# A change to a kernel

A Trainium2 kernel in raw Bass. Each change is traced through the code before it is run; then its result is given, and at the end why.

## The inputs

From the reference program:

~~~python
kernel_name = 'mk_seq_preln_d1_jaxref_r4_45ac32'
~~~

The reference program's inputs, by name, type and shape:

~~~text
L0_attn_x: float32 [2, 2048, 256]
L0_attn_W_B: float32 [16, 256]
L0_attn_W_C: float32 [16, 256]
L0_attn_W_dt1: float32 [64, 256]
L0_attn_W_dt2: float32 [256, 64]
L0_attn_b_dt2: float32 [256]
L0_attn_log_A: float32 [256, 16]
L0_attn_D_skip: float32 [256]
L0_ffn_Wr: float32 [256, 8]
L0_ffn_br: float32 [8]
L0_ffn_W1: float32 [8, 256, 1024]
L0_ffn_b1: float32 [8, 1024]
L0_ffn_W2: float32 [8, 1024, 256]
L0_ffn_b2: float32 [8, 256]
~~~

## The kernel

This version passes the check below. Parts that the changes do not touch are left out, as marked.

~~~python
from contextlib import ExitStack
from itertools import accumulate
import numpy as np
import concourse.bass as bass
from concourse import mybir
F32 = mybir.dt.float32
BF16 = mybir.dt.bfloat16
U32 = mybir.dt.uint32
ALU = mybir.AluOpType
ACT = mybir.ActivationFunctionType
AX = mybir.AxisListType
P = 128
B, T, D = 2, 2048, 256
N = 16
R = 64
E, H = 8, 1024
ROWS = B * T
TC = 512
NC = T // TC
NQ = B * NC
TI = TC // P
# ... lines 22 to 29 stand in the diff
KEPT = [m // N % NC < NC - 1 for m in range(N * NQ)]
# ... lines 31 to 38 stand in the diff
HEAD = 12
LEVELS = BATCHES[0][1] * TI
# ... lines 41 to 47 stand in the diff
for _name, _w in SMALL.items():
    OFF[_name] = (_at, _at + _w)
    _at += _w
SW = _at
FIRST = ("xn0", "xn1", "bcd", "dt2_0", "brow", "dt2_1", "vlast")
# ... lines 53 to 56 left out
def hops(q):
    if q + 1 < NQ:
        at = {1: ("cbt", q), 3: ("xn0", q + 1), 4: ("xn1", q + 1), 5: ("bcd", q + 1), 6: ("brow", q + 1),
              7: ("dt2_0", q + 1), 10: ("dt2_1", q + 1), 13: ("u01", q), 14: ("u23", q), 15: ("vlast", q + 1)}
        if q:
            at |= {8: ("xnr0", q - 1), 9: ("xnr1", q - 1), 11: ("route", q - 1)}
        if q == BATCHES[0][1] + 1:
            at |= {0: ("rank", BATCHES[0][1] - 1)}
    else:
        at = {1: ("cbt", q), 3: ("u01", q), 4: ("u23", q), 6: ("lists", 0), 8: ("xnr0", q - 1), 9: ("xnr1", q - 1),
              10: ("route", q - 1), 13: ("turn", 0), 15: ("rank", 6)}
    return at
TAIL = LATE
HOP, BANK, BEFORE, READ = {}, {}, {}, {}
_read = {"free": 0, "freev": 0}
_on = [None, None, None]
for _hop in ([(name, 0) for name in FIRST] + [x for q in range(NQ) for _, x in sorted(hops(q).items())]
# ... lines 74 to 86 left out
    elif _name == "rank":
        READ[_hop] = ("slot", [b for _, b in BATCHES].index(_q + 1) + 1)
    else:
        _by = "freev" if _name in ("u01", "u23") else "free"
        _read[_by] += 1
        READ[_hop] = (_by, _read[_by])
# ... lines 93 to 98 stand in the diff
    return POOL_BEFORE[max(g, 0)]
def vector_before(g):
    return max(g, 0) - pool_before(g)
# ... lines 102 to 113 left out
def build(nc, x, small, w1, w2, b2, out):
    with ExitStack() as ctx:
        def sb(name, shape, dt=F32):
            return ctx.enter_context(nc.sbuf_tensor(name, shape, dt))
        def ps(name, shape):
            return ctx.enter_context(nc.psum_tensor(name, shape, F32))
        def sem(name):
            return ctx.enter_context(nc.semaphore(name))
        xrows = x.rearrange("b t d -> (b t) d")
        outrows = out.rearrange("b t d -> (b t) d")
        token_rows = nc.dram_tensor("token_rows", [ROWS, 2 * D], F32, kind="Internal").ap()
        lists = nc.dram_tensor("lists", [E * ROWS, 1], F32, kind="Internal").ap()
        c_rows = nc.dram_tensor("c_rows", [2, N, TC], F32, kind="Internal").ap()
        sm = sb("sm", [P, SW])
        def col(name, a=0, b=None):
            lo, hi = OFF[name]
            return sm[:, lo + a:(hi if b is None else lo + b)]
        ident = col("ident")
        w1_sb = sb("w1_sb", [P, KD, E * H])
        w2_sb = sb("w2_sb", [P, E * KH * D])
        b2_sb = sb("b2_sb", [P, E * D])
        negA = sb("negA", [P, KD * N])
        invA = sb("invA", [P, KD * N])
        table_of_u = col("skip")
        tri_bf = sb("tri_bf", [P, P], BF16)
        ones_bf = sb("ones_bf", [P, P], BF16)
        def x_ahead(q):
# ... lines 141 to 147 stand in the diff
        HB, HC, AT, CT = 0, NH, NH + NHC, NH + NHC + NA
        A = [ring(AT + i) for i in range(NA)]
        hb = [ring(HB + i) for i in range(NH)]
        hc = [ring(HC + i) for i in range(NHC)]
        RINGS = (E * KH * D - ring_at) // TC
        CbX = sb("CbX", [P, (CT + NB - RINGS) * TC])
        Cb = [ring(CT + i) if CT + i < RINGS else CbX[:, (CT + i - RINGS) * TC:(CT + i - RINGS + 1) * TC]
              for i in range(NB)]
        def hb_of(g):
            return hb[pool_before(g) % NH]
        def last_of_pair(m):
            a = ring_at + pool_before(KD * m) % NH * TC
# ... lines 160 to 167 stand in the diff
        vlast = [sb(f"vlast{b}", [P, KD * N]) for b in range(B)]
        xins = [sb(f"xin{b}", [P, TI * D]) for b in range(B)]
        xin = [xins[b][:, :].rearrange("p (i d) -> p i d", d=D) for b in range(B)]
        xnTs = sb("xnT", [P, KD * TC])
        xnT = [xnTs[:, h * TC:(h + 1) * TC] for h in range(KD)]
        tail = sb("tail", [P, TI * D])
        dts = [sb(f"dt{b}", [P, KD * TC]) for b in range(B)]
        mag = sb("mag", [P, KD * TC])
        bcds = sb("bcd", [P, TC])
        bcd = bcds[0:CBD + 1, :]
        hlast = [sb(f"hlast{b}", [P, ITEMS]) for b in range(B)]
        z = [sb(f"z{h}", [P, TC]) for h in range(KD)]
        cbt = z[0][0:N + 1, :]
        row = sb("row", [P, TI, 2 * D])
        xnrTs = sb("xnrT", [P, KD * TC])
        xnrT = [xnrTs[:, h * TC:(h + 1) * TC] for h in range(KD)]
# ... lines 184 to 200 left out
        runs = [stx[:, 0:E * (LEVELS + 1)]] + [sb(f"run{a}", [P, E * ((b - a) * TI + 1)])[:, :]
                                               for a, b in BATCHES[1:]]
# ... lines 203 to 207 left out
        yo = [CbX[:, i * D:(i + 1) * D] for i in range(4)]
        mrow = [bcds[:, :], mag[:, 0:2 * D], mag[:, 2 * D:4 * D], Csbs[:, H:H + 2 * D]]
# ... lines 210 to 212 left out
        cum = col("tri", 0, E + 1)
        ntile = col("tri", 16, 16 + E)
        ntok = col("tri", 24, 24 + E)
        early = col("tri", 120, 120 + E)
        red = col("tri", 32, 33)
        zeros = tail[:, 0:BAND]
        big = tail[:, 0:TC]
        big2 = tail[:, TC:2 * TC]
        tile_e = col("tri", 40, 40 + MT)
        tile_c = col("tri", 80, 80 + MT)
# ... lines 223 to 227 left out
        WW = ps("WW", [P, NW * 512])
        bank = [WW[:, i * 512:(i + 1) * 512] for i in range(NW)]
        misc = [ps(f"misc{i}", [P, 512]) for i in range(2)]
# ... lines 231 to 238 stand in the diff
        yps = misc
        s_small = sem("small_loaded")
        s_w = sem("w1_loaded")
# ... lines 242 to 262 left out
        s_C = [sem(f"C_spread{i}") for i in range(NB)]
        s_pab = sem("softplus_abs")
        s_pm = sem("softplus_log")
        s_pms = sem("softplus_exp")
        s_dt = sem("dt_ready")
        s_cb = sem("cb_rows_ready")
        s_skip = sem("u_table_ready")
        s_R = sem("band_ready")
        s_wv = sem("w_ready")
        s_a = sem("a_ready")
        s_h = sem("h_ready")
        s_hl = sem("h_last_kept")
        s_hlv = sem("h_last_kept_by_vector")
        s_hc = sem("hC_ready")
        s_Cs = sem("C_copied")
# ... lines 278 to 315 left out
        def _(eng):
            def load_x(q):
                eng.dma_start(xin[q % 2], xrows[q * TC:(q + 1) * TC, :].rearrange("(i p) d -> p i d", p=P))\
                   .then_inc(s_x, 16)
            def store_rows(q):
                eng.wait_ge(s_xn2, q + 1)
                eng.dma_start(token_rows[q * TC:(q + 1) * TC, :].rearrange("(i p) d -> p i d", p=P),
# ... lines 323 to 326 left out
                wait_read(eng, "bcd", q)
                eng.dma_start(c_rows[q % 2], bcd[0:N, :]).then_inc(s_crow, 16)
            def spread_C(m):
# ... lines 330 to 337 stand in the diff
                for n in range(N):
                    spread_C(N * q + n)
                    if n == 4 and 0 < q and q + 1 < NQ:
                        eng.wait_ge(s_wv, ITEMS * q)
# ... lines 342 to 349 left out
                    if 0 <= N * q + n - NB < 20:
                        load_weights(N * q + n - NB)
# ... lines 352 to 366 left out
            def refill(i):
                a = ring_at + i * TC
                eng.dma_start(w2_sb[:, a:a + TC], w2[:, a:a + TC]).then_inc(s_w2b, 16)
# ... lines 370 to 385 stand in the diff
                    if 0 <= g - 4 - (end - NHC):
                        eng.wait_ge(s_y, g - 4 + 1)
                        refill(HC + (g - 4) % NHC)
            eng.wait_ge(s_far, 1)
            eng.dma_start(lists.rearrange("(p c) o -> p (c o)", p=P), farf).then_inc(s_init, 16)
            for q in range(1, NQ):
                eng.dma_start(x_ahead(q), xrows[q * TC:(q + 1) * TC, :]
                              .rearrange("(i p) d -> p i d", p=P)).then_inc(s_ahead[q - 1], 16)
            eng.dma_start(b2_sb[:, band_at:], b2[:, band_at:]).then_inc(s_b2, 16)
# ... lines 395 to 403 left out
        def _(eng):
# ... lines 405 to 408 left out
            eng.memset(zeros, 0.0).then_inc(s_pconst, 1)
# ... lines 410 to 413 left out
            def rstd(which, count):
                eng.wait_ge(s_var[which], count)
                wait(eng, (s_xn, s_xn2)[which], count - 1)
                eng.tensor_tensor(ve[which][:, :], mv[which][:, :, 1], eps[:, :], ALU.add)
                eng.tensor_tensor(nm[which][:, :], zero[:, 0:1].to_broadcast([P, TI]), mv[which][:, :, 0],
                                  ALU.subtract).then_inc(s_eps, 1)
# ... lines 420 to 425 left out
                eng.tensor_tensor(nm[which][:, :], nm[which][:, :], rs[which][:, :], ALU.mult)\
                   .then_inc(s_rs[which], 1)
            def start_ahead():
                eng.wait_ge(s_varx, 1)
                eng.tensor_tensor(vex[:, :], mvx[:, :, 1], eps[:, 0:1].to_broadcast([P, AH]), ALU.add)
                eng.tensor_tensor(nmx[:, :], zero[:, 0:1].to_broadcast([P, AH]), mvx[:, :, 0],
                                  ALU.subtract).then_inc(s_eps, 1)
                own["n"] += 1
            def rstd_ahead(q):
                tiles = slice((q - 1) * TI, q * TI)
# ... lines 436 to 440 left out
                eng.tensor_tensor(sgx[:, tiles], vex[:, tiles], rnx[:, q - 1, 0:TI], ALU.mult)
                eng.tensor_tensor(rnx[:, q - 1, TI:2 * TI], nmx[:, tiles], rnx[:, q - 1, 0:TI], ALU.mult)\
                   .then_inc(s_rsx, 1)
            def row_products(q, b):
                wait_read(eng, "brow", q)
                if q:
                    eng.wait_ge(s_full, HOP["cbt", q - 1] + 1)
                eng.tensor_tensor(cbrow[:, :, 0:N], brow[b][:, :, 0:N], brow[b][:, :, N:2 * N], ALU.mult)\
# ... lines 449 to 468 stand in the diff
                eng.wait_ge(s_Cs, i + 1)
                wait(eng, s_y, g - NHC + 1)
                eng.tensor_tensor(hc[g % NHC], hb_of(g), Csb[i % NCS][:, :], ALU.mult).then_inc(s_hcp, 1)
            def enlist(batch, tiles):
                wait_alone(eng, s_slot, batch + 1, s_pconst)
                for k in tiles:
                    eng.indirect_dma_start(
                        out=lists, out_offset=bass.IndirectOffsetOnAxis(ap=slotu[:, k:k + 1], axis=0),
                        in_=col("tok0", k, k + 1), in_offset=None).then_inc(s_scat, 16)
            def emit(q):
# ... lines 479 to 486 stand in the diff
                            keep_h(m - 1)
                    if pooled(KD * m):
                        make_hc(KD * m)
                    if first and 1 <= n < NQ:
                        rstd_ahead(n)
                    if n == 14 and not last:
# ... lines 493 to 499 left out
                    if last and n < 2:
                        enlist(0, (n + 14,))
                    if last and 8 <= n < 11:
                        gather(n - 8, n - 8, 0)
                        b1_copy(n - 8, n - 8)
            def gather(t, u, r):
# ... lines 506 to 508 left out
                listed = BATCHES[0][1] * TC if isinstance(t, int) and t < SURE else ROWS
                c = eng.value_load(tile_cu[0:1, bass.ds(t, 1)], min_val=0, max_val=E * CAP)
                wait(eng, s_yo, t - 3)
# ... lines 512 to 517 left out
            def b1_copy(t, u):
                wait(eng, s_g, t - 3)
# ... lines 520 to 523 left out
                eng.indirect_dma_start(
                    out=outrows, out_offset=bass.IndirectOffsetOnAxis(ap=ocol[u][:, :], axis=0),
                    in_=yo[u], in_offset=None,
                    bounds_check=ROWS - 1, oob_is_err=False).then_inc(s_out[u], 16)
# ... lines 528 to 535 stand in the diff
            make_hc(ITEMS * NQ - 1)
            eng.wait_ge(s_hcp, POOL_BEFORE[-1])
            def step(t, u, r):
# ... lines 539 to 554 left out
        def _(eng):
            eng.preload_act_table_set("natural_log_exp_and_others")
            eng.wait_ge(s_small, 16)
            eng.activation(negA[:, :], col("logA"), ACT.Exp).then_inc(s_Ae, 1)
            def evac(name, q):
# ... lines 560 to 563 left out
                elif name == "bcd":
                    wait(eng, s_crow, 16 * q)
                    eng.activation(bcd[0:CBD, :], source[0:CBD, :], ACT.Copy).then_inc(s_free, 1)
# ... lines 567 to 569 left out
                elif name in ("dt2_0", "dt2_1"):
                    h = int(name[-1])
                    eng.activation(mag[:, h * TC:(h + 1) * TC], source[:, :], ACT.Abs).then_inc(s_pab, 1)
                elif name == "vlast":
                    eng.activation(vlast[b][:, :], source[:, 0:KD * N], ACT.Copy).then_inc(s_free, 1)
# ... lines 575 to 578 left out
            def soft_exp(q, h):
                part = slice(h * TC, (h + 1) * TC)
                eng.wait_ge(s_pab, KD * q + h + 1)
                eng.activation(mag[:, part], mag[:, part], ACT.Exp, scale=-1.0).then_inc(s_pms, 1)
            def soft_log(q, h):
                part = slice(h * TC, (h + 1) * TC)
                eng.wait_ge(s_pms, KD * q + h + 1)
                eng.activation(mag[:, part], mag[:, part], ACT.Ln, bias=1.0).then_inc(s_pm, 1)
            def norm1(q, tiles, rs, nm):
                for i in tiles:
                    ins = eng.activation(xin[q % B][:, i, :], xin[q % B][:, i, :], ACT.Identity,
# ... lines 590 to 592 left out
            def norm2(q, tiles):
                if 0 in tiles:
                    eng.wait_ge(s_rs[1], q + 1)
                for i in tiles:
                    ins = eng.activation(row[:, i, 0:D], row[:, i, D:2 * D], ACT.Identity,
                                         scale=rs[1][:, i:i + 1], bias=nm[1][:, i:i + 1])
# ... lines 599 to 606 stand in the diff
                   .then_inc(s_Cs, 1)
# ... lines 608 to 615 stand in the diff
                eng.activation(A[g % NA], dts[q % B][:, h * TC:(h + 1) * TC], ACT.Exp,
                               scale=negA[:, h * N + n:h * N + n + 1]).then_inc(s_a, 1)
            def emit(q):
                first, last, at = q == 0, q == NQ - 1, hops(q)
                for n in range(N):
                    m = N * q + n
                    for h in range(KD):
                        if pooled(KD * m + h):
                            copy_C(KD * m + h)
                    exp_a(KD * m + 2)
                    if n == 0 and not first:
                        evac("vlast", q)
                    exp_a(KD * m + 3)
                    if n - 1 in at and at[n - 1][0] not in UNEVACUATED:
                        evac(*at[n - 1])
                    if not last:
# ... lines 632 to 670 left out
            eng.wait_ge(s_wv, ITEMS * (NQ - 1))
# ... lines 672 to 676 left out
            def gelus(t, u):
                eng.wait_ge(s_b1, t + 1)
                wait(eng, s_yp, t - 1)
# ... lines 680 to 696 left out
        def _(eng):
            def fill(name, q):
                b, to, before = q % B, spot(name, q), BEFORE[name, q]
# ... lines 700 to 705 left out
                if name in ("xn0", "xn1"):
# ... lines 707 to 710 left out
                    for i in range(TI):
                        mm = eng.transpose(to[:, i * P:(i + 1) * P], xin[b][:, i, h * P:(h + 1) * P], ident)
                elif name == "bcd":
                    wait_read(eng, "xn1", q)
                    for h in range(KD):
                        mm = eng.matmul(to[0:CBD, :], col("wcd", h * CBD, (h + 1) * CBD), xnT[h],
                                        start=(h == 0), stop=(h == KD - 1))
                elif name == "brow":
                    wait_read(eng, "bcd", q)
                    for i in range(TI):
                        mm = eng.transpose(to[:, i * 2 * N:(i + 1) * 2 * N], bcd[0:2 * N, i * P:(i + 1) * P],
                                           ident[0:2 * N, 0:2 * N])
                elif name in ("dt2_0", "dt2_1"):
                    h = int(name[-1])
                    wait_read(eng, "bcd", q)
                    mm = eng.matmul(to[:, :], col("wdt2", h * P, (h + 1) * P)[0:CBD + 1, :], bcd[:, :], start=True,
                                    stop=True)
                elif name == "vlast":
                    eng.wait_ge(s_cb, 2 * q + 2)
                    for h in range(KD):
                        mm = eng.matmul(to[:, h * N:(h + 1) * N], xin[b][:, TI - 1, h * P:(h + 1) * P], blast[:, :],
                                        start=True, stop=True)
                elif name == "cbt":
                    eng.wait_ge(s_cb, 2 * q + 1)
                    for i in range(TI):
                        mm = eng.transpose(to[0:N + 1, i * P:(i + 1) * P], cbrow[:, i, :], ident)
                elif name in ("u01", "u23"):
                    wait_read(eng, "cbt", q)
                    for i in range(2):
                        k = i + (2 if name == "u23" else 0)
                        mm = eng.matmul(to[:, i * D:(i + 1) * D], cbt[:, k * P:(k + 1) * P],
                                        table_of_u[0:N + 1, :], start=True, stop=True)
                elif name in ("xnr0", "xnr1"):
                    h = int(name[-1])
                    eng.wait_ge(s_xn2, q + 1)
                    for i in range(TI):
                        mm = eng.transpose(to[:, i * P:(i + 1) * P], row[:, i, h * P:(h + 1) * P], ident)
                elif name == "route":
                    wait_read(eng, "xnr1", q)
                    for i in range(TI):
                        for h in range(KD):
                            mm = eng.matmul(to[:, i * E:(i + 1) * E], xnrT[h][:, i * P:(i + 1) * P],
                                            col("wr", h * E, (h + 1) * E), start=(h == 0), stop=(h == KD - 1))
                elif name == "rank":
# ... lines 755 to 757 left out
                    totals = to[:, 128:128 + (tiles + 1) * E].rearrange("p (e i) -> p i e", i=tiles + 1)
                    eng.wait_ge(s_oh, batch + 1)
                    eng.matmul(to[:, 0:tiles * E], tri_bf[:, :], chosen, start=True, stop=True)
                    mm = eng.matmul(totals[:, 1:, :], ones_bf[:, :], onehot[:, 0:tiles, :], start=True, stop=True)
                elif name == "lists":
                    eng.wait_ge(s_lists, 16 * (q + 1))
                    for i in range(E * CAP // P):
                        mm = eng.transpose(to[:, i * P:(i + 1) * P], lists_in[:, i * P:(i + 1) * P], ident)
                elif name == "turn":
                    for t in range(2):
                        eng.wait_ge(s_row[t], 16)
                        for h in range(KD):
# ... lines 770 to 798 stand in the diff
                    eng.wait_ge(s_hc, vector_before(g) + 1)
                if j == 0:
                    wait(eng, s_z, 2 * q)
                for i in range(TI):
                    at = i * D + h * P
                    mm = eng.matmul(YY[:, at:at + P], hc[g % NHC][:, i * P:(i + 1) * P], ident, is_transpose=True,
                                    start=(j == 0 and i % 2 == 0), stop=(j == ITEMS - 1), skip_group_check=True)
                mm.then_inc(s_y, 1)
            def emit(q):
# ... lines 808 to 817 stand in the diff
            for i in range(80):
                eng.matmul(bank[1][:, 0:P], ones_bf[:, :], ones_bf[:, :], start=True, stop=True)
            for i in range(24):
                r = 64 * (i % 2)
                eng.matmul(bank[i % 2][:, 0:BAND], zeros[r:r + 64, 0:P], zeros[r:r + 64, 0:BAND], start=True, stop=True)
            eng.wait_ge(s_small, 16)
            eng.wait_ge(s_ones, 1)
            for name in FIRST[:-1]:
                fill(name, 0)
                if name == "xn1":
                    eng.wait_ge(s_const, 1)
                    for h in range(KD):
# ... lines 830 to 837 stand in the diff
            def turn_x(t, u, r):
                eng.wait_ge(s_row[u], 16 * (r + 1))
                if isinstance(t, int) and t == 2:
                    eng.wait_ge(s_z, 2 * NQ)
                wait(eng, s_xT, t)
                for h in range(KD):
                    mm = eng.transpose(xTps[:, h * P:(h + 1) * P], mrow[u][:, h * P:(h + 1) * P], ident)
                mm.then_inc(s_xTp, 1)
            def hidden(t, u):
                if isinstance(t, int) and t < 2:
                    for g in range(ITEMS * NQ - NW + 2 * t, ITEMS * NQ - NW + 2 * t + 2):
                        if pooled(g):
                            eng.wait_ge(s_h, g + 1)
                        else:
                            eng.wait_ge(s_hc, vector_before(g) + 1)
# ... lines 853 to 857 left out
                wait(eng, s_g, t - 1)
                for j in range(KH):
                    for h in range(KD):
                        mm = eng.matmul(hps[u % 2][:, j * P:(j + 1) * P], w1c[u % 2][h][:, j * P:(j + 1) * P],
                                        xT[u % 2][:, h * P:(h + 1) * P],
                                        start=(h == 0), stop=(h == KD - 1))
                    if j % 4 == 3:
                        mm.then_inc(s_hps, 1)
            def outputs(t, u):
                if isinstance(t, int) and t == 0:
                    eng.wait_ge(s_w2a, 16 * 4)
                    eng.wait_ge(s_w2b, 16 * RINGS)
# ... lines 870 to 873 left out
                wait(eng, s_ys, t - 1)
                for j in range(KH):
                    mm = eng.matmul(yps[u % 2][:, 0:D], hT[u % 2][:, j * P:(j + 1) * P],
                                    w2_sb[:, bass.ds(e * KH * D + j * D, D)],
                                    start=(j == 0), stop=(j == KH - 1))
                mm.then_inc(s_yp, 1)
# ... lines 880 to 900 left out
        def _(eng):
# ... lines 902 to 910 left out
            def aggregate(which, count):
                wait(eng, (s_xn, s_xn2)[which], count)
# ... lines 913 to 916 left out
            def ln1_stats(q, tiles):
                eng.wait_ge(s_x, 16 * (q + 1))
                for i in tiles:
                    stats(0, i, xin[q % B][:, i, :])
            eng.memset(bcd[CBD:CBD + 1, :], 1.0).then_inc(s_ones, 1)
# ... lines 922 to 924 left out
            for i in range(2):
                ins = eng.tensor_scalar(xin[0][:, i, :], xin[0][:, i, :], rs[0][:, i:i + 1], nm[0][:, i:i + 1], ALU.mult,
# ... lines 927 to 929 left out
            eng.wait_ge(s_Ae, 1)
            done(eng.tensor_scalar(negA[:, :], negA[:, :], -1.0, None, ALU.mult), "tab")
            done(eng.tensor_scalar(invA[:, :], negA[:, :], 1e-8, None, ALU.add), "tab")
# ... lines 933 to 970 stand in the diff
                part = slice(h * TC, (h + 1) * TC)
                eng.scalar_tensor_tensor(dts[q % B][:, part], spot(f"dt2_{h}", q)[:, :], 0.0, mag[:, part], ALU.max,
                                         ALU.add).then_inc(s_dt, 1)
# ... lines 974 to 977 left out
            def u_times_x(q, which):
                name = ("u01", "u23")[which]
                eng.wait_ge(s_full, HOP[name, q] + 1)
                if which == 0:
                    wait(eng, s_z, 2 * q)
# ... lines 983 to 986 left out
                for i in range(2):
                    k = 2 * which + i
                    ins = eng.scalar_tensor_tensor(tail[:, k * D:(k + 1) * D], spot(name, q)[:, i * D:(i + 1) * D],
                                                   std_of(q, k), xin[q % B][:, k, :], ALU.add, ALU.mult)
                ins.then_inc(s_freev, 1)
            def finish_rows(q, which):
                eng.wait_ge(s_y, ITEMS * (q + 1))
                wait_read(eng, "u23", q)
                wait(eng, s_store, 16 * q)
# ... lines 996 to 1003 left out
            def logits(q):
                rows, mine = spot("route", q), lg[:, q * TI:(q + 1) * TI, :]
# ... lines 1006 to 1058 left out
            def first_table(step):
                part = misc[1]
# ... lines 1061 to 1098 left out
            def emit(q):
                first, last = q == 0, q == NQ - 1
                def between(j, gap):
                    if not first:
# ... lines 1103 to 1108 left out
                        if (j, gap) == ((24, 0) if last else (26, 0)):
                            logits(q - 1)
                    if not last and (j, gap) in ((20, 0), (27, 0)):
                        dt_add(q + 1, int(j == 27))
                    if (j, gap) in (((9, 1), (11, 1)) if last else ((28, 1), (30, 1))):
                        u_times_x(q, j // (11 if last else 30))
# ... lines 1115 to 1120 left out
                    if last and (j, gap) == (15, 0):
                        keep_ids(0)
                    if last and (j, gap) in ((27, 0), (27, 1), (28, 0), (29, 0)):
                        choose(1, 2 * j + gap - 54 - int(j == 29))
                    if last and (j, gap) == (28, 1):
                        eng.wait_ge(s_full, HOP["turn", 0] + 1)
                        eng.tensor_copy(z[0][:, :], spot("turn", 0)).then_inc(s_xT, 2)
                for j in range(ITEMS):
# ... lines 1129 to 1138 stand in the diff
                for i in range(TI):
                    k = (q - 1) * TI + i
                    eng.bn_stats(stx[:, k * 6:(k + 1) * 6], x_ahead(q)[:, i, :]).then_inc(s_ln, 1)
# ... lines 1142 to 1154 left out
            def copy_W1(t, u):
                wait(eng, s_hps, 2 * t - 2)
# ... lines 1157 to 1160 left out
            def copy_xT(t, u):
                eng.wait_ge(s_xTp, t - 1)
                wait(eng, s_hps, 2 * t - 2)
                eng.tensor_copy(xT[u % 2], xTps).then_inc(s_xT, 1)
            eng.wait_ge(s_w, 16 * KD * E)
            eng.wait_ge(s_wv, ITEMS * NQ)
# ... lines 1167 to 1207 left out
            def finish(t, u, r):
                e = eng.value_load(tile_eu[0:1, bass.ds(t, 1)], min_val=0, max_val=E - 1)
                wait(eng, s_out[u], 16 * r)
# ... lines 1211 to 1215 left out
                eng.tensor_tensor(yo[u], yo[u], mrow[u][:, D:2 * D], ALU.add).then_inc(s_yo, 1)
            def step(t, u, r):
                if not (isinstance(t, int) and t + 2 >= MT):
                    copy_W1(t + 2, (u + 2) % 4)
                    if isinstance(t, int) and t == 2:
                        for part in range(4):
                            choose(2, part)
# ... lines 1223 to 1234 left out
def kernel(**inputs):
    import concourse.bacc as bacc
    from concourse.bass_utils import run_bass_kernel_spmd
    a = {k.removeprefix("L0_"): np.asarray(v) for k, v in inputs.items()}
    def halves(w):
        return w.reshape(KD, P, -1).transpose(1, 0, 2).reshape(P, -1)
    f = np.float32
    one = np.arange(P)
    wdt2 = np.zeros((P, D), f)
    wdt2[2 * N:CBD] = a["attn_W_dt2"].T
# ... lines 1245 to 1253 stand in the diff
        wcd=halves(np.concatenate([a["attn_W_C"], a["attn_W_B"], a["attn_W_dt1"]]).T), wdt2=wdt2, skip=skip, band=band,
        last=(one == P - 1).astype(f)[:, None],
        b1=a["ffn_b1"].reshape(E, KH, P).transpose(2, 0, 1).reshape(P, -1),
        tri=(one[:, None] < one[None, :]).astype(f),
        e_less8=np.tile(np.arange(E, dtype=f) - E, (P, 1)),
        e_base=np.tile(np.arange(E, dtype=f) * ROWS, (P, 1)),
        tok0=(np.arange(NQ)[None, :, None] * TC + np.arange(TI)[None, None, :] * P
              + one[:, None, None]).reshape(P, -1).astype(f),
        j128=np.tile(np.arange(32, dtype=f) * P, (P, 1)),
        tile_no=np.tile(np.arange(MT, dtype=f), (P, 1)),
        br=np.tile(a["ffn_br"], (P, 1)))
    assert list(parts) == list(SMALL)
    arrays = {
        "x_in": np.ascontiguousarray(a["attn_x"]),
        "small_in": np.ascontiguousarray(np.concatenate(list(parts.values()), axis=1)),
        "w1_in": np.ascontiguousarray(
            a["ffn_W1"].reshape(E, KD, P, H).transpose(2, 1, 0, 3).reshape(P, KD, E * H)),
        "w2_in": np.ascontiguousarray(
            a["ffn_W2"].reshape(E, KH, P, D).transpose(2, 0, 1, 3).reshape(P, E * KH * D)),
        "b2_in": np.ascontiguousarray(np.tile(a["ffn_b2"].reshape(1, -1), (P, 1))),
# ... lines 1274 to 1281 left out
~~~

## The check

Each version is built for the chip and then run in the instruction-level simulator with its race detector on. The run must end, and the outputs must be finite and agree with the reference within bounds. A version can fail by a data race, a semaphore race, a deadlock, NaN or inf, wrong values, a read of memory that it has not written, or a refusal by the build. The simulator fills memory that was never written with NaN and refuses most reads of bytes that still belong to an earlier tile. The race detector takes semaphore waits and drains, with what follows from them, as order. Queue order serves between TensorE's matmuls and transposes, except in the row-tile case below; on another engine it does not order a compute instruction's write after an earlier compute instruction's read, whatever the distance. It also counts as data races, when nothing orders them, two engines on one PSUM bank and 32-partition quadrant, reads included; two matmuls from different row tiles of one tiling mode into one bank and quadrant; and two Pool instructions in which different Q7 cores both read or both write the same 16 partitions, the cores being counted from each operand's start partition. A wait on an engine's compute instruction covers its earlier compute instructions. Most reads of SBUF or PSUM bytes last written under another tensor's name are refused, padding included.

## Change 1, to the kernel above

~~~diff
--- before.py
+++ after.py
@@ -22,8 +22,8 @@
 KD = D // P
 KH = H // P
 ITEMS = N * KD
-VECTOR_N = [(1, 3, 5, 8, 11, 13)] + [(1, 5, 8, 11)] * 4 + [(1, 3, 5, 8, 11)] * 2 + [(1, 4, 7, 10, 13)]
-POOLED = [g // KD % N not in VECTOR_N[g // ITEMS] for g in range(ITEMS * NQ)]
+VECTOR_UNITS = [(1, 6, 9, 12)] + [(1, 6, 11)] * 6 + [(1, 4, 7, 10, 13)]
+POOLED = [g // KD % N not in VECTOR_UNITS[g // ITEMS] for g in range(ITEMS * NQ)]
 POOL_BEFORE = [0, *accumulate(POOLED)]
 BATCHES = ((0, 4), (4, 7), (7, 8))
 NT = NQ * TI
@@ -31,8 +31,9 @@
 KEPT_POOL = [0, *accumulate(k and POOLED[KD * m] for m, k in enumerate(KEPT))]
 KEPT_VECTOR = [0, *accumulate(k and not POOLED[KD * m] for m, k in enumerate(KEPT))]
 POOL_PAIRS = [m for m in range(N * NQ) if POOLED[KD * m]]
-BAND = P + 1
-NR, NA, NH, NHC, NCS, NW, NB = 4, 4, 8, 8, 3, 4, 6
+HALF = P // 2
+BAND = 2 * (HALF + 1)
+NR, NA, NH, NHC, NCS, NW, NB = 3, 4, 8, 8, 3, 4, 6
 CBD = 2 * N + R
 MT = ROWS // P + E - 1
 SURE = -(-(BATCHES[0][1] * TC - E * (P - 1)) // P)
@@ -41,7 +42,7 @@
 CAP = ROWS // P
 FAR = 1.0e6
 EPS = 1e-5
-SMALL = dict(ident=P, logA=KD * N, wr=KD * E, wcd=KD * CBD, wdt2=D, skip=D, band=BAND, last=1,
+SMALL = dict(ident=P, logA=KD * N, wr=KD * E, wcd=KD * CBD, wdt2=D, skip=D, band=HALF + 1, last=1,
              b1=E * KH, tri=P, e_less8=E, e_base=E, tok0=NT, j128=32, tile_no=MT, br=E)
 OFF = {}
 _at = 0
@@ -93,6 +94,12 @@
 def wait(eng, sem, value):
     if not (isinstance(value, int) and value <= 0):
         eng.wait_ge(sem, value)
+def place(g):
+    q, j = divmod(g, ITEMS)
+    return q, j // 4 * 2 + j % 2, j // 2 % 2
+def last_use(c):
+    q, n = divmod(c, N)
+    return ITEMS * q + n // 2 * 4 + 2 + n % 2
 def pooled(g):
     return POOLED[g]
 def pool_before(g):
@@ -141,7 +148,7 @@
             half, at = divmod((q - 1) * TI * D, E * H)
             return w1_sb[:, half, at:at + TI * D].rearrange("p (i d) -> p i d", d=D)
         ring_at = (E // 4) * KH * D
-        band_at = (NR - 1) * TI * BAND
+        band_at = NR * TI * BAND
         def ring(i):
             a = ring_at + i * TC
             return w2_sb[:, a:a + TC]
@@ -160,8 +167,7 @@
             return w2_sb[:, a:a + KD * TC].rearrange("p (h t) -> p h t", h=KD)[:, :, TC - 1]
         Csbs = sb("Csb", [P, NCS * TC])
         Csb = [Csbs[:, i * TC:(i + 1) * TC] for i in range(NCS)]
-        bands = [b2_sb[:, i * TI * BAND:(i + 1) * TI * BAND].rearrange("p (i t) -> p i t", t=BAND)
-                 for i in range(NR - 1)] + [sb("band3", [P, TI, BAND])[:, :, :]]
+        bands = [b2_sb[:, i * TI * BAND:(i + 1) * TI * BAND].rearrange("p (i t) -> p i t", t=BAND) for i in range(NR)]
         brow = [sb(f"brow{b}", [P, TI, 2 * N])[:, :, :] for b in range(B)]
         cbrow = sb("cbrow", [P, TI, N + 1])
         blast = sb("blast", [P, N])
@@ -231,8 +237,10 @@
         YY = ps("YY", [P, 1024])
         def spot(name, q):
             return (misc[0][:, :], misc[1][:, :], YY[:, 512:1024])[BANK[name, q]]
-        def last_in_banks(g):
-            return WW[:, g % NW * 512:(g % NW + KD) * 512].rearrange("p (h t) -> p h t", h=KD)[:, :, TC - 1]
+        def unit(m):
+            return WW[:, m % 2 * 1024:(m % 2 + 1) * 1024]
+        def w_of(g):
+            return unit(g // 2).rearrange("p (t s) -> p s t", s=2)[:, g % 2, :]
         scratch = misc[1][:, 288:512]
         hps = [WW[:, 0:1024], WW[:, 1024:2048]]
         xTps = YY[:, 0:D]
@@ -330,8 +338,9 @@
                 q, n = divmod(m, N)
                 if n == 0:
                     eng.wait_ge(s_crow, 16 * (q + 1))
-                wait(eng, s_hc, vector_before(KD * (m - NB + 1)))
-                wait(eng, s_Cs, pool_before(KD * (m - NB + 1)))
+                if m >= NB:
+                    wait(eng, s_hc, vector_before(last_use(m - NB) + 1))
+                    wait(eng, s_Cs, pool_before(last_use(m - NB) + 1))
                 eng.dma_start(Cb[m % NB], c_rows[q % 2, n:n + 1, :].to_broadcast([P, TC]))\
                    .then_inc(s_C[m % NB], 16)
             def chunk(q):
@@ -370,16 +379,18 @@
             def refill_rings():
                 end = ITEMS * NQ
                 for g in range(end - 2 * NHC, end + 4):
-                    if g == end - NA - 3:
+                    if g == end - 2:
                         eng.wait_ge(s_wv, end)
                         eng.dma_start(b2_sb[:, 0:band_at], b2[:, 0:band_at]).then_inc(s_b2, 16)
                     if end - NA <= g < end:
                         eng.wait_ge(s_h, g + 1)
                         refill(AT + g % NA)
-                    if g < end and g % KD and g // KD + NB >= N * NQ and CT + g // KD % NB < RINGS:
-                        wait(eng, s_hc, vector_before(g + 1))
-                        wait(eng, s_Cs, pool_before(g + 1))
-                        refill(CT + g // KD % NB)
+                    if g < end and place(g)[2]:
+                        c = place(g)[0] * N + place(g)[1]
+                        if c + NB >= N * NQ and CT + c % NB < RINGS:
+                            wait(eng, s_hc, vector_before(g + 1))
+                            wait(eng, s_Cs, pool_before(g + 1))
+                            refill(CT + c % NB)
                     if g < end and pooled(g) and pool_before(g) + NH >= POOL_BEFORE[-1]:
                         eng.wait_ge(s_hcp, pool_before(g) + 1)
                         refill(HB + pool_before(g) % NH)
@@ -449,20 +460,20 @@
                    .then_inc(s_cb, 1)
                 eng.tensor_tensor(blast[:, :], brow[b][:, TI - 1, N:2 * N], col("last").to_broadcast([P, N]), ALU.mult)\
                    .then_inc(s_cb, 1)
-            def make_band(m):
-                q, n = divmod(m, N)
+            def make_band(pair):
+                q, p = divmod(pair, N // 2)
                 wait_read(eng, "brow", q)
-                wait(eng, s_wv, KD * (m - NR + 1))
-                eng.tensor_tensor(bands[m % NR], col("band").unsqueeze(1).to_broadcast([P, TI, BAND]),
-                                  brow[q % B][:, :, N + n:N + n + 1].to_broadcast([P, TI, BAND]), ALU.mult)\
-                   .then_inc(s_R, 1)
+                wait(eng, s_wv, 4 * (pair - NR + 1))
+                eng.tensor_tensor(bands[pair % NR].rearrange("p i (t s) -> p i t s", s=2),
+                                  col("band").unsqueeze(1).unsqueeze(3).to_broadcast([P, TI, HALF + 1, 2]),
+                                  brow[q % B][:, :, N + 2 * p:N + 2 * p + 2].unsqueeze(2)
+                                  .to_broadcast([P, TI, HALF + 1, 2]), ALU.mult).then_inc(s_R, 1)
             def keep_h(m):
-                q, n = divmod(m, N)
-                eng.wait_ge(s_h, KD * (m + 1))
+                q, n, h = place(2 * m)
+                eng.wait_ge(s_h, 2 * (m + 1))
                 wait_read(eng, "vlast", q)
-                eng.tensor_tensor(hlast[q % B][:, :].rearrange("p (h n) -> p h n", h=KD)[:, :, n], last_of_pair(m),
-                                  vlast[q % B][:, :].rearrange("p (h n) -> p h n", h=KD)[:, :, n], ALU.subtract)\
-                   .then_inc(s_hl, 1)
+                eng.tensor_tensor(hlast[q % B][:, h * N + n:h * N + n + 2], last_of_pair(m),
+                                  vlast[q % B][:, h * N + n:h * N + n + 2], ALU.subtract).then_inc(s_hl, 1)
             def make_hc(g):
                 i = pool_before(g)
                 eng.wait_ge(s_h, g + 1)
@@ -479,8 +490,8 @@
                 b, first, last = q % B, q == 0, q == NQ - 1
                 for n in range(N):
                     m = N * q + n
-                    if m + 3 < N * NQ:
-                        make_band(m + 3)
+                    if m % 2 == 0 and m // 2 + 2 < N // 2 * NQ:
+                        make_band(m // 2 + 2)
                     if m > 0 and pooled(KD * m - 1):
                         make_hc(KD * m - 1)
                         if KEPT[m - 1]:
@@ -528,8 +539,8 @@
             rstd(0, 1)
             eng.tensor_tensor(sg0[:, :], ve[0][:, :], rs[0][:, :], ALU.mult).then_inc(s_sg, 1)
             row_products(0, 0)
-            for m in range(3):
-                make_band(m)
+            for pair in range(2):
+                make_band(pair)
             start_ahead()
             for q in range(NQ):
                 emit(q)
@@ -599,8 +610,8 @@
                 if TI - 1 in tiles:
                     ins.then_inc(s_xn2, 1)
             def copy_C(g):
-                i, m = pool_before(g), g // KD
-                n, h = m % N, g % KD
+                i, (q, n, h) = pool_before(g), place(g)
+                m = N * q + n
                 eng.wait_ge(s_C[m % NB], 16 * (m // NB + 1))
                 wait(eng, s_hcp, i - NCS + 1)
                 eng.activation(Csb[i % NCS][:, :], Cb[m % NB], ACT.Copy, scale=invA[:, h * N + n:h * N + n + 1])\
@@ -608,8 +619,7 @@
             def exp_a(g):
                 if g >= ITEMS * NQ:
                     return
-                q, j = divmod(g, ITEMS)
-                n, h = divmod(j, KD)
+                q, n, h = place(g)
                 if n == 0:
                     eng.wait_ge(s_dt, KD * q + h + 1)
                 wait(eng, s_h, g - NA + 1)
@@ -770,29 +780,39 @@
                             mm = eng.transpose(to[:, t * D + h * P:t * D + (h + 1) * P], mrow[t][:, h * P:(h + 1) * P],
                                                ident)
                 mm.then_inc(s_full, 1)
-            def make_w(g):
-                if g >= ITEMS * NQ:
+            def make_w(m, part):
+                if m >= N * NQ:
                     return
-                m, h = divmod(g, KD)
-                x_rows, bank_of_w = xin[m // N % B], bank[g % NW]
-                if h == 0:
-                    eng.wait_ge(s_R, m + 1)
-                if g >= NW:
-                    if pooled(g - NW):
-                        eng.wait_ge(s_h, g - NW + 1)
-                    else:
-                        eng.wait_ge(s_hc, vector_before(g - NW) + 1)
-                for i in range(TI):
-                    width = min(BAND, TC - i * P)
-                    mm = eng.matmul(bank_of_w[:, i * P:i * P + width], x_rows[:, i, h * P:(h + 1) * P],
-                                    bands[m % NR][:, i, 0:width], start=(i == 0), stop=(i == TI - 1),
-                                    skip_group_check=True)
-                mm.then_inc(s_wv, 1)
+                pair, h = divmod(m, 2)
+                x_rows, band, to = xin[m // N % B], bands[pair % NR], unit(m)
+                def product(r, k, at=0, width=BAND, start=False):
+                    rows = slice(HALF * r, HALF * r + HALF)
+                    a = 2 * (P * k + HALF * r) + at
+                    return eng.matmul(to[:, a:a + width], x_rows[rows, k, h * P:(h + 1) * P],
+                                      band[rows, k, at:at + width], start=start, stop=not start, skip_group_check=True)
+                if part == 0:
+                    if h == 0:
+                        eng.wait_ge(s_R, pair + 1)
+                    if m >= 2:
+                        if pooled(2 * m - 4):
+                            eng.wait_ge(s_h, 2 * m - 2)
+                        else:
+                            eng.wait_ge(s_hc, vector_before(2 * m - 2))
+                    product(0, 0, start=True)
+                    product(1, 2, start=True)
+                    product(0, 1)
+                    product(1, 3, width=2 * HALF)
+                    product(1, 1, at=2 * HALF, width=2)
+                else:
+                    product(0, 2)
+                    product(1, 0)
+                    product(0, 3)
+                    product(1, 1, width=2 * HALF).then_inc(s_wv, 2)
             def add_y(g):
                 if g < 0:
                     return
-                q, j = divmod(g, ITEMS)
-                h = j % KD
+                q, _, h = place(g)
+                j = g % ITEMS
                 if pooled(g):
                     eng.wait_ge(s_hcp, pool_before(g) + 1)
                 else:
@@ -808,10 +828,10 @@
                 at = hops(q)
                 for n in range(N):
                     m = N * q + n
+                    make_w(m + 2, 0)
                     add_y(KD * m - 4)
+                    make_w(m + 2, 1)
                     add_y(KD * m - 3)
-                    make_w(KD * m + 4)
-                    make_w(KD * m + 5)
                     if n in at:
                         fill(*at[n])
             eng.wait_ge(s_pconst, 6)
@@ -830,8 +850,9 @@
                         mm = eng.transpose(bank[0][0:N, h * P:(h + 1) * P], invA[:, h * N:(h + 1) * N], ident)
                     mm.then_inc(s_skip, 1)
             eng.wait_ge(s_skip, 2)
-            for g in range(4):
-                make_w(g)
+            for part in range(2):
+                for m in range(2):
+                    make_w(m, part)
             fill(FIRST[-1], 0)
             for q in range(NQ):
                 emit(q)
@@ -933,38 +954,36 @@
             eng.reciprocal(invA[:, :], invA[:, :]).then_inc(s_const, 1)
             eng.tensor_copy(tri_bf[:, :], col("tri")).then_inc(s_const, 1)
             def scan(g):
-                q, j = divmod(g, ITEMS)
-                n, h = divmod(j, KD)
+                q, n, h = place(g)
                 eng.wait_ge(s_wv, g + 1)
                 eng.wait_ge(s_a, g + 1)
                 pi = pool_before(g)
-                if q % NC and h == 0:
+                if q % NC and g % KD == 0:
                     if pooled(g - ITEMS):
                         eng.wait_ge(s_hl, KEPT_POOL[g // KD - N + 1])
                     else:
                         eng.wait_ge(s_hlv, KEPT_VECTOR[g // KD - N + 1])
                 if pooled(g) and pi >= NH:
-                    if h == 0 and KEPT[POOL_PAIRS[(pi - NH) // KD]]:
+                    if g % KD == 0 and KEPT[POOL_PAIRS[(pi - NH) // KD]]:
                         eng.wait_ge(s_hl, KEPT_POOL[POOL_PAIRS[(pi - NH) // KD] + 1])
                     eng.wait_ge(s_hcp, pi - NH + 1)
-                eng.tensor_tensor_scan(hb_of(g) if pooled(g) else bank[g % NW], bank[g % NW], A[g % NA],
+                eng.tensor_tensor_scan(hb_of(g) if pooled(g) else w_of(g), w_of(g), A[g % NA],
                                        hlast[(q - 1) % 2][:, h * N + n:h * N + n + 1] if q % NC else 0.0,
                                        ALU.add, ALU.mult)\
                    .then_inc(s_h, 1)
             def keep_h(g):
-                q, n = g // ITEMS, g // KD % N
+                q, n, h = place(g - 1)
                 eng.wait_ge(s_h, g + 1)
                 wait_read(eng, "vlast", q)
-                eng.tensor_tensor(hlast[q % B][:, :].rearrange("p (h n) -> p h n", h=KD)[:, :, n], last_in_banks(g - 1),
-                                  vlast[q % B][:, :].rearrange("p (h n) -> p h n", h=KD)[:, :, n], ALU.subtract)\
-                   .then_inc(s_hlv, 1)
+                eng.tensor_tensor(hlast[q % B][:, h * N + n:h * N + n + 2], unit(g // 2)[:, 1022:1024],
+                                  vlast[q % B][:, h * N + n:h * N + n + 2], ALU.subtract).then_inc(s_hlv, 1)
             def make_hc(g):
-                m, h = divmod(g, KD)
-                n = m % N
+                q, n, h = place(g)
+                m = N * q + n
                 eng.wait_ge(s_h, g + 1)
                 eng.wait_ge(s_C[m % NB], 16 * (m // NB + 1))
                 wait(eng, s_y, g - NHC + 1)
-                eng.scalar_tensor_tensor(hc[g % NHC], bank[g % NW], invA[:, h * N + n:h * N + n + 1],
+                eng.scalar_tensor_tensor(hc[g % NHC], w_of(g), invA[:, h * N + n:h * N + n + 1],
                                          Cb[m % NB], ALU.mult, ALU.mult).then_inc(s_hc, 1)
             def dt_add(q, h):
                 eng.wait_ge(s_pm, KD * q + h + 1)
@@ -1129,10 +1148,11 @@
                     g = ITEMS * q + j
                     scan(g)
                     between(j, 0)
-                    if g % KD and not pooled(g) and KEPT[g // KD]:
-                        keep_h(g)
-                    if g and not pooled(g - 1):
+                    if g % KD and not pooled(g):
                         make_hc(g - 1)
+                        if KEPT[g // KD]:
+                            keep_h(g)
+                        make_hc(g)
                     between(j, 1)
             for q in range(1, NQ):
                 eng.wait_ge(s_ahead[q - 1], 16)
@@ -1245,9 +1265,9 @@
     wdt2[CBD] = a["attn_b_dt2"]
     skip = np.zeros((P, D), f)
     skip[N] = a["attn_D_skip"]
-    band = np.zeros((P, BAND), f)
-    band[one, one] = 1.0
-    band[one, one + 1] = -1.0
+    band = np.zeros((P, HALF + 1), f)
+    band[one, one % HALF] = 1.0
+    band[one, one % HALF + 1] = -1.0
     parts = dict(
         ident=np.eye(P, dtype=f), logA=halves(a["attn_log_A"]),
         wr=halves(a["ffn_Wr"]),
~~~

### Trace

1. Hunks in order.
- `VECTOR_UNITS` replaces `VECTOR_N`, so `POOLED` and all its counts change.
- `HALF=64`, `BAND=130`, `NR=3`. The `band` column block becomes 65 wide.
- `place` and `last_use` redefine g: a unit m is now one h with two n.
- `band_at = NR*TI*BAND`, and all bands live in `b2_sb`.
- `unit(m)` is two PSUM banks of `WW`. `w_of(g)` takes every second column.
- `spread_C` and `refill_rings` take new release counts on `s_hc`, `s_Cs`.
- Pool `make_band` works per pair, and `keep_h` uses contiguous `hlast` columns.
- `copy_C` and `exp_a` index through `place`.
- TensorE `make_w(m, part)` uses 64-row products, and `s_wv` rises by 2 per unit. `add_y` uses `place`. `emit` interleaves parts and `add_y`. The start-up loop is reordered.
- VectorE `scan`, `keep_h`, `make_hc` and their order change. The host `band` uses `one % HALF`.

2. Indices. `place` gives j=0: n0 h0; j=1: n1 h0; j=2: n0 h1; j=3: n1 h1; j=31: n15 h1. `last_use` gives 2 for c=0, 3 for c=1 and 31 for c=15, which are the h=1 positions. `spread_C(6)` waits for `vector_before(3)` and `pool_before(3)`, which count every reader of C row 0. This index map is consistent.

3. Band space and values. Three bands take 3*4*130=1560 columns of the 2048 in `b2_sb`, and the start-up `b2` load starts at 1560. `zeros` is `tail[:, 0:130]`, and its memset covers the same 130 columns. Row `one` has +1 at `one%64` and -1 at the next t, both interleaved over s. The Pool operands have shape [128,4,65,2] on both inputs and the output. The reuse wait for pair 3 is `s_wv >= 4`, meaning both units of pair 0 are complete, because each raises `s_wv` by 2 at its last product.

4. Do the products cover a unit? Start column is 2*(128k+64r)+at.
- Part 0: (0,0) 0..129 bank 0, start; (1,2) 640..769 bank 1, start; (0,1) 256..385 bank 0; (1,3) 896..1023 bank 1; (1,1,at=128) 512..513 bank 1.
- Part 1: (0,2) 512..641 bank 1; (1,0) 128..257 bank 0; (0,3) 768..897 bank 1; (1,1) 384..511 bank 0.
All 1024 columns are written, and none crosses a bank. Each bank has a single `start=True`, issued before the other products of that bank, so under the PSUM page's rule a later product overwrites where the bit is clear and adds where it is set. The sums come out right provided the writes land in order.

5. Reuse of a unit. `make_w(2,0)` waits for `s_h >= 2` if unit 0 is pooled, and `place` pairs put both its scans at g=0,1. For vector unit 1, `make_w(3,0)` waits for `vector_before(4)`=2. VectorE's `keep_h` reads `[:, 1022:1024]` before `make_hc(g)` raises `s_hc`, so that wait covers the keep. The other unit occupies two other banks, so a scan beside a product has no bank in common with it.

6. Carry. Unit 1 of chunk 0 writes `hlast[:, h*N+n : +2]` with `place(g-1)`=(0,0,1): columns 16,17. Chunk 1's scans at j=2,3 read h*N+n=16,17. `s_hlv` is indexed by unit g//KD-N, so the wait matches. On Pool, `keep_h(m)` takes `place(2*m)` and `last_of_pair`, whose two `hb` slots are s=0,1 in that order. Values agree.

7. ACT: `exp_a(2)` is n=0, h=1 and waits `s_dt >= 2`; `exp_a(1)` is n=1, h=0, already behind the h=0 wait. The indices hold.

8. Do row tiles meet in a bank? Operands `x_rows[rows,...]` and `band[rows,...]` start at partition 0 for r=0 and 64 for r=1, so these are two row tiles of one 64-row mode. All output partitions are 0..127, so all four quadrants. Inside part 0, tile 0 uses bank 0 and tile 1 uses bank 1. Inside part 1 the roles swap: tile 0 writes bank 1 and tile 1 writes bank 0. Each part is clean alone. Across parts, the PSUM page of the Trainium skill says different row tiles may not write one bank at the same time and that software must synchronise them; queue order does not serve.

9. What separates the parts? In `emit`, a middle trip q=1, n=5 (m=21): `make_w(23,0)`, `add_y(38)`, `make_w(23,1)`. `add_y` issues 128-row transposes, which share rows with both tiles and stand in the queue between tile 1 of part 0 and tile 0 of part 1. The last trip m=127 issues no product because `m >= N * NQ` returns. In steady state these transposes stand between the parts, but no wait or drain there covers the products of part 0.

10. First trips. q=0, n=0: `make_w(2,0)`, then `add_y(KD*0-4)` = `add_y(-4)`. Its code is `if g < 0: return`, so nothing is issued. `make_w(2,1)` follows directly, and its branch has no wait at all. The stream is `product(1, 1, at=2 * HALF, width=2)`, tile 1, columns 512..513 of unit 2; then `product(0, 2)`, tile 0, columns 512..641 of the same bank. They share bank, quadrants and even two columns, with neither semaphore nor full-row matmul between. The same holds for (0,1) in bank 0 against (1,0), which share 256..257. At n=1, `add_y(-2)` also returns, so unit 3 repeats it. From n=2, `add_y(0)` is real.

11. Start-up loop: `make_w(0,0)`, `make_w(1,0)`, `make_w(0,1)`, `make_w(1,1)`. Between unit 0's parts stand only five 64-row products of unit 1. The last tile-1 write to bank 1 by unit 0 and its tile-0 `product(0, 2)` are separated by distance alone; `make_w(1,0)` has h=1 and m<2, so it brings no wait. That is unordered too, and earlier in time. Matmul completion in program order was measured, but it does not license two row tiles in one bank.

12. Progress. `make_w(m+2,0)` now stands before `add_y(KD*m-4)`. It needs unit m finished; VectorE `make_hc(2m+1)` needs `s_y >= 2m-6`, while the previous trip left 2m-4. No cycle there. The position of `finish_rows` is in lines left out, so its margin against the later `add_y` is not decided here.

13. Weighing: indices, band values, carries and buffer releases close. The open fault is on every schedule: start-up units 0 and 1, then units 2 and 3 in chunk 0, among others, have both row tiles writing one bank with no order. The forecast is a data race on `WW`, met at the start-up products. The remaining doubt is how strictly the detector judges separated or adjacent row-tile products.

Verdict before the run: it fails with a data race (chance of passing: 27 in 100).

### Result

The version failed with a data race.

~~~text
PsumBankConflict: PSUM bank conflict (core 0): PE WRITE(WW) and the earlier PE WRITE(WW) both use PSUM bank 1, partitions 0-31, and nothing orders them: the earlier instruction is PE instruction #127 and engine PE is only synchronized with PE instructions through #121. PSUM collision: two Tensor Engine matmuls from different row tiles (stationary operands at SBUF partitions 64 and 0, tiling mode 64x128) write the same PSUM bank quadrant (partitions 0-127 and 0-127) without ordering. The PE array runs different row tiles of one tiling mode concurrently; on trn2 this is NRT error 1004 (PSUM_COLLISION) at 4 or more fp32 columns per matmul and silently wrong sums at 1-2 columns.
Prior Instruction I-4881 :  PE Matmult out=[dt.float32@WW_set+512:[[2048, 128], [1, 2]]] in=[dt.float32@b2_sb_set+131330:[[2048, 64], [1, 2]], dt.float32@xin0_set+65792:[[1024, 64], [1, 128]]] start_tensor_calc=False stop_tensor_calc=True tile_size=(64, 128) tile_position=(64, 0) 
Current Instruction I-4887 :  PE Matmult out=[dt.float32@WW_set+512:[[2048, 128], [1, 130]]] in=[dt.float32@b2_sb_set+260:[[2048, 64], [1, 130]], dt.float32@xin0_set+512:[[1024, 64], [1, 128]]] start_tensor_calc=False stop_tensor_calc=True tile_size=(64, 128) tile_position=(0, 0) 
~~~

## Trying a fix

Step 11 found this. Matmul I-4881 is `product(1, 1, at=2 * HALF, width=2)`, I-4887 is `product(0, 2)`: unit 0, bank 1, row tiles 64 and 0. Step 10's first trips share it. A semaphore inside `make_w`, between its parts, orders every caller.

~~~diff
--- before.py
+++ after.py
@@ -278,4 +278,5 @@
         s_R = sem("band_ready")
         s_wv = sem("w_ready")
+        s_wpart = sem("w_first_part_ready")
         s_a = sem("a_ready")
         s_h = sem("h_ready")
@@ -803,6 +804,7 @@
                     product(0, 1)
                     product(1, 3, width=2 * HALF)
-                    product(1, 1, at=2 * HALF, width=2)
+                    product(1, 1, at=2 * HALF, width=2).then_inc(s_wpart, 1)
                 else:
+                    eng.wait_ge(s_wpart, m + 1)
                     product(0, 2)
                     product(1, 0)
@@ -851,6 +853,6 @@
                     mm.then_inc(s_skip, 1)
             eng.wait_ge(s_skip, 2)
-            for part in range(2):
-                for m in range(2):
+            for m in range(2):
+                for part in range(2):
                     make_w(m, part)
             fill(FIRST[-1], 0)
~~~

The last product of part 0 raises `s_wpart`, and part 1 waits for exactly that count, so both row tiles are ordered in every unit. With the start-up loop running by unit, unit 1's increment no longer stands ahead of unit 0's wait. The wait needs only earlier TensorE work and cannot close a cycle by itself. The remaining risk is a fault hidden so far, such as `finish_rows` waiting for an `add_y` that now follows `make_w(m + 2, 0)`; its place is left out. Chance of passing: 77 in 100.

The patched version passed the check.

The run confirms that with part 1 waiting on `s_wpart` no row-tile conflict remains, and that the `finish_rows` order feared in the forecast causes no deadlock; the patched version was not run on a chip. The patch cures the fault. It gives up the interleaving of units 0 and 1 at start-up. No run tested that loop swap alone, nor whether the wait is needed where `add_y` issues transposes.

## Why change 1 failed

The deciding rule is in the check and in the PSUM page of the Trainium skill: queue order does not order writes of different row tiles of one tiling mode into one bank and quadrant. In the kernel before change 1 each product of `make_w` used all 128 rows, one row tile, so queue order sufficed.

A chip is exposed too: the page reports error 1004 or silently wrong sums. For the named pair, with five products between, actual overlap is not run; in chunk 0 at n=0 and n=1 the two products are adjacent.

The trace in hindsight. The forecast was right, and by the true cause. Step 8 found the two row tiles changing banks between the parts, and step 11 found the very pair of the message. Steps 8 and 11 hold and decide the case.

The result settles the doubt about how strictly the detector judges products that stand apart: the distance of five 64-row products does not help. Whether the transposes of `add_y` would separate the parts in steady state is not run, because the patched version waits in every unit. Step 10's adjacent pair was not reached in the failing run. Step 12 left the margin of `finish_rows` open on left-out lines; the patched version keeps the same order there and passes.

To carry over. When a matmul is split into products over fewer than 128 partitions, list for each PSUM bank and quadrant which row tile writes it and in what order, and at every change of tile look for what orders the two writes, such as a semaphore wait that covers the earlier one, trying the first trips where the work placed between them returns early.
